# A change to a kernel

A Trainium2 kernel in raw Bass. Each change is traced through the code before it is run; then its result is given, and at the end why.

## The inputs

The reference program's inputs, by name, type and shape:

~~~text
dense_ctx: float32 [512, 16]
ids: int32 [512, 64]
tbl_0: float32 [1000, 16]
tbl_1: float32 [1250, 16]
tbl_2: float32 [125000, 16]
tbl_3: float32 [1000, 16]
tbl_4: float32 [12500, 16]
tbl_5: float32 [125000, 16]
tbl_6: float32 [1250, 16]
tbl_7: float32 [125000, 16]
tbl_8: float32 [125000, 16]
tbl_9: float32 [125000, 16]
tbl_10: float32 [12500, 16]
tbl_11: float32 [1000, 16]
tbl_12: float32 [125000, 16]
tbl_13: float32 [125000, 16]
tbl_14: float32 [125000, 16]
tbl_15: float32 [1000, 16]
tbl_16: float32 [12500, 16]
tbl_17: float32 [125000, 16]
tbl_18: float32 [1250, 16]
tbl_19: float32 [1250, 16]
tbl_20: float32 [1250, 16]
tbl_21: float32 [125000, 16]
tbl_22: float32 [1000, 16]
tbl_23: float32 [125000, 16]
tbl_24: float32 [125000, 16]
tbl_25: float32 [1250, 16]
tbl_26: float32 [125000, 16]
tbl_27: float32 [1250, 16]
tbl_28: float32 [1250, 16]
tbl_29: float32 [12500, 16]
tbl_30: float32 [12500, 16]
tbl_31: float32 [12500, 16]
tbl_32: float32 [12500, 16]
tbl_33: float32 [125000, 16]
tbl_34: float32 [12500, 16]
tbl_35: float32 [12500, 16]
tbl_36: float32 [1000, 16]
tbl_37: float32 [1250, 16]
tbl_38: float32 [1000, 16]
tbl_39: float32 [12500, 16]
tbl_40: float32 [1000, 16]
tbl_41: float32 [1250, 16]
tbl_42: float32 [1250, 16]
tbl_43: float32 [1000, 16]
tbl_44: float32 [1250, 16]
tbl_45: float32 [1250, 16]
tbl_46: float32 [12500, 16]
tbl_47: float32 [12500, 16]
tbl_48: float32 [1250, 16]
tbl_49: float32 [1000, 16]
tbl_50: float32 [1000, 16]
tbl_51: float32 [12500, 16]
tbl_52: float32 [12500, 16]
tbl_53: float32 [1000, 16]
tbl_54: float32 [1000, 16]
tbl_55: float32 [1000, 16]
tbl_56: float32 [1000, 16]
tbl_57: float32 [1250, 16]
tbl_58: float32 [1000, 16]
tbl_59: float32 [1000, 16]
tbl_60: float32 [1250, 16]
tbl_61: float32 [1250, 16]
tbl_62: float32 [1250, 16]
tbl_63: float32 [1250, 16]
W_top1: float32 [400, 512]
b_top1: float32 [512]
W_top2: float32 [512, 256]
b_top2: float32 [256]
W_top3: float32 [256, 1]
L0_rec_W0: float32 [128, 4096]
L0_rec_b0: float32 [128]
L0_rec_W1: float32 [128, 8192]
L0_rec_b1: float32 [128]
L0_rec_W2: float32 [128, 8192]
L0_rec_b2: float32 [128]
~~~

## The kernel

This version passes the check below. Parts that the changes do not touch are left out, as marked.

~~~python
from contextlib import ExitStack
import numpy as np
import concourse.bass as bass
from concourse import mybir
F32 = mybir.dt.float32
F32R = mybir.dt.float32r
I32 = mybir.dt.int32
ALU = mybir.AluOpType
ACT = mybir.ActivationFunctionType
AX = mybir.AxisListType
P = 128
BATCH, FIELDS, EMBED, HID, DENSE = 512, 64, 16, 128, 16
COLS = 512
CHUNK_B = COLS // EMBED
CHUNKS = BATCH // CHUNK_B
HALF_B = CHUNK_B // 2
SHIFTS = 8
PAIR_SHIFTS = 4
QUAD = 4
GROUP_B = P // EMBED
BLOCKS = CHUNK_B // GROUP_B
X0_ROWS = 3 * FIELDS
X1_ROWS = HID + SHIFTS
L2_GROUPS = SHIFTS * SHIFTS // QUAD // QUAD
GROUPS = 1 + L2_GROUPS
ALL_GROUPS = CHUNKS * GROUPS
SPLIT_UNITS = 3
L1_SPLIT = SPLIT_UNITS * QUAD
L2_SPLIT = L2_GROUPS * SPLIT_UNITS * QUAD
SPLIT_TILES = L1_SPLIT + L2_SPLIT
L1_PLAIN, L2_PLAIN = QUAD, L2_GROUPS * QUAD
Z_SLOT = {0: 0, 1: 1, 3: 2}
SPLIT_SLOT = {1: 0, 3: 1, 2: 2}
L1_PAIR = {1: 0, 0: 1, 2: 2, 3: 3}
COPIES = PAIR_SHIFTS + SHIFTS
LAND_SLOTS = 3
LANDED = 2 * 16
W2_PART = 16
F_BLOCK = 8
HALF_BLOCKS = FIELDS // F_BLOCK
GRAM_BLOCKS = 2 * HALF_BLOCKS
PLAIN_BLOCKS = W2_PART // F_BLOCK
TOP1, TOP2 = 512, 256
PIECE = COLS // HID
L1_PIECES, SPLIT_PIECES = L1_SPLIT // PIECE, SPLIT_TILES // PIECE
PLAIN_PIECES = (slice(0, COLS), slice(COLS, (L1_PLAIN + 1) * HID))
def piece(weights, k):
    return weights[:, k * PIECE:(k + 1) * PIECE, :].rearrange("p t o -> p (t o)")
def is_plain(k):
    return k % HALF_BLOCKS < PLAIN_BLOCKS
def splits_before(k):
    return sum(not is_plain(n) for n in range(k))
class Chunk:
    def __init__(self, n, r):
        self.n, self.r = n, r
        self.par = r % 2
    def plus(self, k):
        return Chunk(self.n, self.r + k)
    def is_(self, number):
        return isinstance(self.n, int) and 2 * self.n + self.r == number
    def count(self, per_chunk, more=0):
        if isinstance(self.n, int):
            return per_chunk * (2 * self.n + self.r) + more
        return self.n * (2 * per_chunk) + (per_chunk * self.r + more)
    def turn(self, per_turn, more=0):
        if isinstance(self.n, int):
            return per_turn * (self.n + self.r // 2) + more
        return self.n * per_turn + (per_turn * (self.r // 2) + more)
class Group:
    def __init__(self, chunk, j, k=None):
        self.chunk, self.j, self.k = chunk, j, k
        self.is_first = chunk.is_(0) and j == -1
    def count(self, per_group, more=0):
        return self.chunk.count(GROUPS * per_group, per_group * (1 + self.j) + more)
    def copies(self, more=0):
        return self.chunk.count(COPIES, PAIR_SHIFTS + self.k + more)
    def land_slot(self, n):
        return (PAIR_SHIFTS + self.k + n) % LAND_SLOTS
    def landed(self, n):
        return self.chunk.count(LANDED * COPIES // LAND_SLOTS, LANDED * ((PAIR_SHIFTS + self.k + n) // LAND_SLOTS + 1))
def layer1_group(c):
    if c.is_(0):
        return Group(c, -1, -PAIR_SHIFTS)
    if c.is_(1):
        return Group(c.plus(-1), 0, 0)
    return Group(c.plus(-1), 2, 4)
def layer2_group(c, i):
    if c.is_(0):
        return Group(c, i + 1, PAIR_SHIFTS + 2 * i)
    if i < 2 or c.is_(CHUNKS - 1):
        return Group(c, i, 2 * i)
    return Group(c, i + 1, PAIR_SHIFTS + 2 * i)
def build(nc, ids, field_info, tables, dense, w0a, w0b, w0a_split, w0b_split, w1, w1_split, w2, bias, wt1, wt1d, bt1, wt2, bt2, wt3, ident, mask, out):
    x0_scratch = nc.dram_tensor("x0_scratch", (CHUNKS, X0_ROWS, COLS), F32, kind="Internal").ap()
    x1_scratch = nc.dram_tensor("x1_scratch", (CHUNKS, X1_ROWS, COLS), F32, kind="Internal").ap()
    gram_scratch = nc.dram_tensor("gram_scratch", (HID, HALF_BLOCKS, 2 * CHUNKS, F_BLOCK * HALF_B), F32, kind="Internal").ap()
    with ExitStack() as ctx:
        def sb(name, shape, dt=F32):
            return ctx.enter_context(nc.sbuf_tensor(name, shape, dt))
        def ps(name, shape):
            return ctx.enter_context(nc.psum_tensor(name, shape, F32))
        def sem(name):
            return ctx.enter_context(nc.semaphore(name))
        def sb_twice(name, other, shape):
            with nc.sbuf_tensor(other, shape, F32) as whole:
                pass
            return ctx.enter_context(nc.sbuf_tensor(name, shape, F32R)), whole
        rows = sb("rows", [P, CHUNKS * HALF_B], I32)
        rows_chunk = sb("rows_chunk", [P, 2, HALF_B], I32)
        info_sb = sb("info_sb", [P, 3])
        bias_sb = sb("bias_sb", [P, 3])
        bias3_sb = sb("bias3_sb", [P, 1])
        w0_sb = sb("w0_sb", [P, L1_PLAIN + 1, HID])
        w1_sb = sb("w1_sb", [P, L2_PLAIN, HID])
        w_hi = sb("w_hi", [P, SPLIT_TILES, HID], F32R)
        w_lo, w_whole = sb_twice("w_lo", "w_whole", [P, SPLIT_TILES, HID])
        wt3_sb = sb("wt3_sb", [P, TOP2 // P])
        bt1_sb = sb("bt1_sb", [P, TOP1 // P])
        bt2_sb = sb("bt2_sb", [P, TOP2 // P])
        ident_sb = sb("ident_sb", [P, P])
        mask_sb = sb("mask_sb", [P, GROUP_B])
        emb = sb("emb", [P, 2, HALF_B * EMBED])
        x0_shift = sb("x0_shift", [P, 2, SHIFTS, COLS])
        land = sb("land", [P, LAND_SLOTS, COLS])
        z = sb("z", [P, len(Z_SLOT), QUAD, COLS])
        z_hi = sb("z_hi", [P, len(SPLIT_SLOT), QUAD, COLS], F32R)
        z_lo, z_lo_whole = sb_twice("z_lo", "z_lo_whole", [P, len(SPLIT_SLOT), QUAD, COLS])
        z_sq = sb("z_sq", [FIELDS, COLS])
        x1 = sb("x1", [P, COLS])
        x2 = sb("x2", [P, COLS])
        x2t = sb("x2t", [P, COLS])
        blocks = sb("blocks", [P, 2, GROUP_B, FIELDS])
        gram = sb("gram", [P, FIELDS, HALF_B])
        sums = sb("sums", [P, 3, BATCH])
        work = gram[:, :, :].rearrange("p f b -> p (f b)")
        ids_sb, ids_tmp, rows_f = (work[:, k * CHUNKS * HALF_B:(k + 1) * CHUNKS * HALF_B] for k in range(3))
        ids_sb = ids_sb.bitcast(I32)
        z_flat = z[:, :, :, :].rearrange("p a q n -> p (a q n)")
        w0b_split_stage = z_flat[:, 0:L1_SPLIT * HID].rearrange("p (t o) -> p t o", o=HID)
        w0b_split_flat = z_flat[:, 0:L1_SPLIT * HID]
        w0b_stage = z_flat[:, L1_SPLIT * HID:(L1_SPLIT + L1_PLAIN + 1) * HID]
        wt1_sb, wt1d_sb = x0_shift[:, 0, 0:3, :], x0_shift[0:DENSE, 0, 3, :]
        dense_sb = emb[0:DENSE, :, :].rearrange("p a n -> p (a n)")
        w2_first = x0_shift[:, 0, 4:8, :].rearrange("p k (t o) -> p (k t) o", o=HID)
        w2_parts = [w2_first] + [w_whole[:, k * W2_PART:(k + 1) * W2_PART, :] for k in range(3)]
        def gram_view(b):
            return b.rearrange("p q (h n) -> p (q h) n", h=CHUNKS // QUAD).rearrange("p c (f b) -> p c f b", f=F_BLOCK)
        gram_buffers = [gram_view(b) for b in (z[:, 0], z[:, 1], z[:, 2], x0_shift[:, 1, 0:QUAD], x0_shift[:, 1, QUAD:])]
        GRAM_BUFFERS = len(gram_buffers)
        gram_hi, gram_lo = ([gram_view(b[:, slot]) for slot in range(len(SPLIT_SLOT))] for b in (z_hi, z_lo))
        GRAM_SLOTS = len(gram_hi)
        wt2_sb = land[:, 0:2, :].rearrange("p a (h n) -> p (a h) n", h=2)
        h1, h2, y_sb = z[:, 2], z_lo_whole[:, 2], z_sq[0:1, :]
        acc1 = ps("acc1", [P, COLS])
        acc2 = ps("acc2", [P, COLS])
        operand = [ps("operand_even", [P, COLS]), ps("operand_odd", [P, COLS])]
        z_ps = ps("z_ps", [P, 2, COLS])
        turn_gram_ps = ps("turn_gram_ps", [P, COLS])
        x0t_ps = ps("x0t_ps", [P, 2 * BLOCKS, FIELDS])
        def stage_of(k):
            return stage[k if k < L1_PIECES else (k - L1_PIECES) % len(stage)]
        stage = [z_ps[:, 0, :], z_ps[:, 1, :], acc2[:, :], turn_gram_ps[:, :],
                 x0t_ps[:, :, :].rearrange("p b f -> p (b f)")]
        ids_in, const_in, w0_in, w1_in, w1_split_in, top_in = (sem(s) for s in ("ids_in", "const_in", "w0_in", "w1_in", "w1_split_in", "top_in"))
        wt2_in = sem("wt2_in")
        w2_in = [sem(f"w2_in_{k}") for k in range(FIELDS // W2_PART)]
        w2_rounded, w2_split = sem("w2_rounded"), sem("w2_split")
        gram_rounded, gram_split = sem("gram_rounded"), sem("gram_split")
        w_rounded, w_split = sem("w_rounded"), sem("w_split")
        w0_staged = sem("w0_staged")
        rows_step, rows_ready, rows_free, rows_copied, gather_begun = (
            sem(s) for s in ("rows_step", "rows_ready", "rows_free", "rows_copied", "gather_begun"))
        w0_summed = sem("w0_summed")
        gathered = [sem("gathered_even"), sem("gathered_odd")]
        x0_stored = [sem("x0_stored_even"), sem("x0_stored_odd")]
        x0_loaded = [sem("x0_loaded_even"), sem("x0_loaded_odd")]
        x0_rest_loaded = [sem("x0_rest_loaded_even"), sem("x0_rest_loaded_odd")]
        x1_stored, gram_stored = sem("x1_stored"), sem("gram_stored")
        landed = [sem(f"landed_{s}") for s in range(LAND_SLOTS)]
        copied, squared = sem("copied"), sem("squared")
        formed = sem("formed")
        halves_formed = sem("halves_formed")
        rounded = sem("rounded")
        halves_rounded = sem("halves_rounded")
        subtracted = sem("subtracted")
        halves_split = sem("halves_split")
        used = sem("used")
        half_used = sem("half_used")
        x2_turned, x0_turned, gram_done = (sem(s) for s in ("x2_turned", "x0_turned", "gram_done"))
        x1_ready, x2_ready, x2t_ready, gram_staged = (sem(s) for s in ("x1_ready", "x2_ready", "x2t_ready", "gram_staged"))
        sum1_ready, sum2_ready, sum3_ready, block_ready = (sem(s) for s in ("sum1_ready", "sum2_ready", "sum3_ready", "block_ready"))
        bias3_ready = sem("bias3_ready")
        gram_loaded = [sem(f"gram_loaded_{s}") for s in range(GRAM_BUFFERS)]
        gram_used, sp_passed = sem("gram_used"), sem("sp_passed")
        top1_done, top2_done, top3_done = sem("top1_done"), sem("top2_done"), sem("top3_done")
        h1_ready, h2_ready, y_ready, y_stored = sem("h1_ready"), sem("h2_ready"), sem("y_ready"), sem("y_stored")
        block = ctx.enter_context(nc.Block())
        @block.sync
        def _(sp):
            def at(*offsets):
                return [x if isinstance(x, int) else sp.compute_val(x) for x in offsets]
            def wait_all(*waits):
                for s, value in [(s, at(value)[0]) for s, value in waits]:
                    sp.wait_ge(s, value)
                sp.sem_inc(sp_passed, 1)
            sp.dma_start(ids_sb, ids).then_inc(ids_in, 16)
            sp.dma_start(info_sb[:, :], field_info).then_inc(ids_in, 16)
            sp.dma_start(w_whole[:, 0:L1_SPLIT, :], w0a_split).then_inc(w0_in, 16)
            sp.dma_start(w0b_split_stage, w0b_split).then_inc(w0_in, 16)
            sp.dma_start(w0_sb[:, :, :], w0a).then_inc(w0_in, 16)
            sp.dma_start(w0b_stage, w0b).then_inc(w0_in, 16)
            sp.dma_start(w_whole[:, L1_SPLIT:, :], w1_split).then_inc(w1_split_in, 16)
            for t, s in ((bias_sb, bias), (ident_sb, ident), (mask_sb, mask)):
                sp.dma_start(t[:, :], s).then_inc(const_in, 16)
            sp.dma_start(w1_sb[:, :, :], w1).then_inc(w1_in, 16)
            def store_x0(c):
                offsets = at(*(c.count(X0_ROWS * COLS, s * (COLS // 2)) for s in range(2)))
                wait_all((gathered[c.par], c.turn(16 * HALF_B, 16 * HALF_B)))
                for s in range(2):
                    src = emb[s * FIELDS:(s + 1) * FIELDS, c.par, :].rearrange("p (r n) -> p r n", r=1)
                    dst = bass.AP(x0_scratch.tensor, offsets[s],
                                  [[COLS, FIELDS], [FIELDS * COLS, 3], [1, COLS // 2]])
                    sp.dma_start(dst, src.to_broadcast([FIELDS, 3, COLS // 2])).then_inc(x0_stored[c.par], 16)
            def load_copies(c, first, end, loaded, *waits):
                offset, = at(c.count(X0_ROWS * COLS, first * SHIFTS * COLS))
                wait_all(*waits)
                sp.dma_start(x0_shift[:, c.par, first:end], bass.AP(
                    x0_scratch.tensor, offset,
                    [[COLS, P], [SHIFTS * COLS, end - first], [1, COLS]])).then_inc(loaded[c.par], 16)
            def load_x0(c):
                waits = [(x0_stored[c.par], c.turn(32, 32))]
                if not (c.is_(0) or c.is_(1)):
                    waits.append((halves_formed, Group(c.plus(-2), 4).count(2, 2)))
                load_copies(c, 1, 5, x0_loaded, *waits)
            def load_x0_rest(c):
                load_copies(c, 5, SHIFTS, x0_rest_loaded)
            def load_x0_base(c):
                if c.is_(0) or c.is_(1):
                    load_copies(c, 0, 1, x0_rest_loaded)
                else:
                    load_copies(c, 0, 1, x0_rest_loaded,
                                (x0_turned, c.count(1, -1)))
            def load_pair(c, m):
                g = layer1_group(c)
                offsets = at(*(c.count(X0_ROWS * COLS, (half * (FIELDS + PAIR_SHIFTS) + m) * COLS) for half in range(2)))
                slot = g.land_slot(m)
                waits = []
                if not (c.is_(0) and m < LAND_SLOTS):
                    waits.append((copied, g.copies(m - LAND_SLOTS + 1)))
                if m == LAND_SLOTS:
                    waits.append((squared, c.count(1, 1)))
                wait_all(*waits)
                for half in range(2):
                    sp.dma_start(land[half * FIELDS:(half + 1) * FIELDS, slot, :], bass.AP(
                        x0_scratch.tensor, offsets[half], [[COLS, FIELDS], [1, COLS]])).then_inc(landed[slot], 16)
            def store_x1(c):
                offsets = at(c.count(X1_ROWS * COLS), c.count(X1_ROWS * COLS, HID * COLS))
                wait_all((x1_ready, c.count(1, 1)))
                for offset, n in zip(offsets, (HID, SHIFTS)):
                    sp.dma_start(bass.AP(x1_scratch.tensor, offset, [[COLS, n], [1, COLS]]),
                                 x1[0:n, :]).then_inc(x1_stored, 16)
            def load_shift(c, i):
                g, n = layer2_group(c, i // 2), i % 2
                offset, = at(c.count(X1_ROWS * COLS, i * COLS))
                waits = [(copied, g.copies(n - LAND_SLOTS + 1))]
                if i == 0:
                    waits.append((x1_stored, c.count(32, 32)))
                wait_all(*waits)
                sp.dma_start(land[:, g.land_slot(n), :], bass.AP(
                    x1_scratch.tensor, offset, [[COLS, P], [1, COLS]])).then_inc(landed[g.land_slot(n)], LANDED)
            def store_gram(c, half):
                offset, = at(c.count(2 * F_BLOCK * HALF_B, half * F_BLOCK * HALF_B))
                wait_all((gram_staged, c.count(BLOCKS, 2 * half + 2)))
                sp.dma_start(bass.AP(gram_scratch.tensor, offset,
                                     [[2 * CHUNKS * FIELDS * HALF_B, HID], [2 * CHUNKS * F_BLOCK * HALF_B, HALF_BLOCKS],
                                      [1, F_BLOCK * HALF_B]]),
                             gram[:, :, :].rearrange("p (k f) b -> p k (f b)", f=F_BLOCK)).then_inc(gram_stored, 16)
            def round_(c, near_end=False):
                prev, nxt = c.plus(-1), c.plus(1)
                load_x0(nxt)
                load_x0_rest(nxt)
                load_pair(nxt, 0)
                load_pair(nxt, 1)
                load_x0_base(nxt)
                if not c.is_(1):
                    store_gram(c.plus(-2), 1)
                load_pair(nxt, 2)
                load_pair(nxt, 3)
                for i in range(4, SHIFTS):
                    load_shift(c, i)
                store_gram(prev, 0)
                store_x1(nxt)
                for i in range(LAND_SLOTS):
                    load_shift(nxt, i)
                load_shift(nxt, 3)
                if not near_end:
                    store_x0(c.plus(2))
            c0, c1 = Chunk(0, 0), Chunk(0, 1)
            store_x0(c0)
            sp.wait_ge(x0_stored[0], 32)
            load_pair(c0, 0)
            load_x0(c0)
            load_pair(c0, 1)
            load_pair(c0, 2)
            load_x0_rest(c0)
            load_x0_base(c0)
            load_pair(c0, 3)
            store_x0(c1)
            load_x0(c1)
            for m in range(PAIR_SHIFTS):
                load_pair(c1, m)
            load_x0_rest(c1)
            store_x1(c0)
            load_x0_base(c1)
            for i in range(5):
                load_shift(c0, i)
            store_x1(c1)
            for t, s in ((bt1_sb[:, :], bt1), (bt2_sb[:, :], bt2), (wt3_sb[:, :], wt3)):
                sp.dma_start(t, s).then_inc(top_in, 16)
            for i in range(5, SHIFTS):
                load_shift(c0, i)
            for i in range(4):
                load_shift(c1, i)
            store_x0(c0.plus(2))
            round_(c1)
            with sp.Fori(0, (CHUNKS - 4) // 2) as n:
                round_(Chunk(n, 2))
                round_(Chunk(n, 3))
            end = Chunk(0, CHUNKS - 1)
            round_(end.plus(-1), near_end=True)
            for par in range(2):
                sp.wait_ge(x0_stored[par], 16 * CHUNKS)
            sp.dma_start(dense_sb, dense).then_inc(top_in, 16)
            sp.wait_ge(halves_formed, Group(end.plus(-1), 4).count(2, 2))
            sp.wait_ge(x0_turned, CHUNKS - 1)
            sp.dma_start(wt1_sb, wt1).then_inc(top_in, 16)
            sp.dma_start(wt1d_sb, wt1d).then_inc(top_in, 16)
            sp.dma_start(w2_parts[0], w2[:, 0:W2_PART, :]).then_inc(w2_in[0], 16)
            def load_gram(k):
                half, fb = k // HALF_BLOCKS, k % HALF_BLOCKS
                sp.dma_start(gram_buffers[k % GRAM_BUFFERS].rearrange("p c f b -> p (c f b)"), bass.AP(
                    gram_scratch.tensor, (fb * 2 + half) * CHUNKS * F_BLOCK * HALF_B,
                    [[2 * CHUNKS * FIELDS * HALF_B, HID], [1, CHUNKS * F_BLOCK * HALF_B]],
                )).then_inc(gram_loaded[k % GRAM_BUFFERS], 16)
            def reload_gram(k):
                old = k - GRAM_BUFFERS
                if is_plain(old):
                    sp.wait_ge(gram_used, old + 1)
                else:
                    sp.wait_ge(gram_split, splits_before(old) + 1)
                load_gram(k)
            def load_w2(part, groups_used):
                sp.wait_ge(used, Group(end, groups_used).count(4))
                sp.dma_start(w2_parts[part], w2[:, part * W2_PART:(part + 1) * W2_PART, :]).then_inc(w2_in[part], 16)
            for i in range(4, SHIFTS - 1):
                load_shift(end, i)
            store_gram(end.plus(-2), 1)
            load_shift(end, SHIFTS - 1)
            load_w2(1, 1)
            load_w2(2, 2)
            store_gram(end.plus(-1), 0)
            load_w2(3, 3)
            sp.wait_ge(copied, CHUNKS * COPIES)
            sp.dma_start(wt2_sb, wt2).then_inc(wt2_in, 16)
            sp.wait_ge(gram_stored, 2 * 16 * (CHUNKS - 2))
            sp.wait_ge(used, QUAD * ALL_GROUPS)
            load_gram(0)
            store_gram(end.plus(-1), 1)
            load_gram(1)
            load_gram(2)
            store_gram(end, 0)
            sp.wait_ge(x0_turned, CHUNKS)
            load_gram(3)
            load_gram(4)
            reload_gram(5)
            reload_gram(6)
            store_gram(end, 1)
            reload_gram(7)
            sp.wait_ge(gram_stored, 2 * 16 * CHUNKS)
            for k in range(HALF_BLOCKS, GRAM_BLOCKS):
                reload_gram(k)
            sp.wait_ge(y_ready, 1)
            sp.dma_start(out.rearrange("b o -> o b"), y_sb).then_inc(y_stored, 16)
            sp.wait_ge(y_stored, 16)
            sp.wait_ge(x1_stored, 32 * CHUNKS)
        @block.gpsimd
        def _(pool):
            def begin_gathers(c):
                pool.wait_ge(rows_copied, c.count(1, 1))
                pool.sem_inc(gather_begun, 1)
            def gather(c, js):
                for j in js:
                    pool.indirect_dma_start(
                        out=emb[:, c.par, j * EMBED:(j + 1) * EMBED], out_offset=None, in_=tables,
                        in_offset=bass.IndirectOffsetOnAxis(ap=rows_chunk[:, c.par, j:j + 1], axis=0),
                    ).then_inc(gathered[c.par], 16)
            def low_part(g, pos):
                slot = SPLIT_SLOT[pos]
                pool.wait_ge(rounded, g.count(2, (pos + 1) // 2))
                pool.tensor_tensor(z_lo[:, slot], z[:, Z_SLOT[pos]], z_hi[:, slot].bitcast(F32),
                                   ALU.subtract).then_inc(subtracted, 1)
            def round_(c, look_up=True, groups=GROUPS):
                done = 0
                for j in range(groups):
                    for pos in (1, 3):
                        low_part(Group(c, j), pos)
                        if look_up and done == 0:
                            begin_gathers(c.plus(2))
                        if look_up:
                            upto = -(-HALF_B * (2 * j + pos // 2 + 1) // (2 * groups))
                            gather(c.plus(2), range(done, upto))
                            done = upto
            for c in (Chunk(0, 0), Chunk(0, 1)):
                begin_gathers(c)
                gather(c, range(HALF_B))
            low_part(layer1_group(Chunk(0, 0)), 3)
            with pool.Fori(0, (CHUNKS - 2) // 2) as n:
                round_(Chunk(n, 0))
                round_(Chunk(n, 1))
            round_(Chunk(0, CHUNKS - 2), look_up=False)
            round_(Chunk(0, CHUNKS - 1), look_up=False, groups=L2_GROUPS)
        @block.vector
        def _(dve):
            dve.wait_ge(ids_in, 32)
            for part, cols in enumerate((slice(0, 2 * HALF_B), slice(2 * HALF_B, CHUNKS * HALF_B))):
                step = 3 * part
                dve.tensor_scalar(ids_tmp[:, cols], ids_sb[:, cols], 0.0, info_sb[:, 0:1], ALU.is_lt, ALU.mult).then_inc(rows_step, 1)
                dve.wait_ge(rows_step, step + 1)
                dve.tensor_tensor(rows_f[:, cols], ids_tmp[:, cols], ids_sb[:, cols], ALU.add).then_inc(rows_step, 1)
                dve.wait_ge(rows_step, step + 2)
                dve.tensor_scalar(ids_tmp[:, cols], rows_f[:, cols], 0.0, info_sb[:, 1:2], ALU.max, ALU.min).then_inc(rows_step, 1)
                dve.wait_ge(rows_step, step + 3)
                dve.tensor_scalar(rows[:, cols], ids_tmp[:, cols], info_sb[:, 2:3], None, ALU.add).then_inc(rows_ready, 1)
            w0_flat = w0_sb[:, :, :].rearrange("p t o -> p (t o)")
            for k in range(L1_PIECES):
                dve.wait_ge(w0_staged, k + 1)
                dve.tensor_tensor(stage[k], piece(w_whole, k), stage[k], ALU.add).then_inc(w0_summed, 1)
            for k, cols in enumerate(PLAIN_PIECES):
                bank = stage[L1_PIECES + k][:, 0:cols.stop - cols.start]
                dve.wait_ge(w0_staged, L1_PIECES + k + 1)
                dve.tensor_tensor(w0_flat[:, cols], w0_flat[:, cols], bank, ALU.add).then_inc(w0_summed, 1)
            for k in range(SPLIT_PIECES):
                dve.wait_ge(w_rounded, k + 1)
                dve.tensor_tensor(piece(w_lo, k), stage_of(k), piece(w_hi, k).bitcast(F32),
                                  ALU.subtract).then_inc(w_split, 1)
            dve.wait_ge(const_in, 48)
            dve.tensor_scalar(bias3_sb[:, :], bias_sb[:, 2:3], float(EMBED), None, ALU.mult).then_inc(bias3_ready, 1)
            def times(bank, tiles, x0_tiles):
                return operand[bank][:, :].rearrange("p (q n) -> p q n", q=1).to_broadcast([P, tiles, COLS]), x0_tiles
            def form(g, pos, bank, x0_tiles):
                if not g.is_first:
                    if pos == 0:
                        dve.wait_ge(used, g.count(4, -3))
                    else:
                        dve.wait_ge(subtracted, g.count(2, -2 + (pos + 1) // 2))
                dve.tensor_tensor(z[:, Z_SLOT[pos]], *times(bank, QUAD, x0_tiles), ALU.mult).then_inc(formed, 1)
            def form_half(g, half, bank, x0_tiles):
                if not g.is_first or half:
                    dve.wait_ge(halves_split, g.count(2, half))
                dve.tensor_tensor(z_ps[:, :, :], *times(bank, 2, x0_tiles), ALU.mult).then_inc(halves_formed, 1)
            def split_half(g, half):
                dve.wait_ge(halves_rounded, g.count(2, half + 1))
                tiles = slice(2 * half, 2 * half + 2)
                dve.tensor_tensor(z_lo[:, SPLIT_SLOT[2], tiles], z_ps[:, :, :],
                                  z_hi[:, SPLIT_SLOT[2], tiles].bitcast(F32), ALU.subtract).then_inc(halves_split, 1)
            def layer1(c, pos, half=None):
                g, pair = layer1_group(c), L1_PAIR[pos]
                if half != 1:
                    dve.wait_ge(copied, g.copies(pair + 1))
                if pair == 0:
                    dve.wait_ge(x0_loaded[c.par], c.turn(16, 16))
                if half is None:
                    form(g, pos, pair % 2, x0_shift[:, c.par, 1:5])
                else:
                    form_half(g, half, pair % 2, x0_shift[:, c.par, 1 + 2 * half:3 + 2 * half])
            def layer2(c, i, pos, half=None):
                g = layer2_group(c, i)
                if pos in (1, 2) and half != 1:
                    dve.wait_ge(copied, g.copies(pos // 2 + 1))
                if i == 0 and pos == 1:
                    dve.wait_ge(x0_rest_loaded[c.par], c.turn(32, 32))
                tile = QUAD * (pos % 2)
                if half is None:
                    form(g, pos, pos // 2, x0_shift[:, c.par, tile:tile + QUAD])
                else:
                    form_half(g, half, pos // 2, x0_shift[:, c.par, tile + 2 * half:tile + 2 * half + 2])
            def form_block(c, b):
                if b == 0:
                    dve.wait_ge(x0_turned, c.count(1, 1))
                if not (c.is_(0) and b < 2):
                    dve.wait_ge(gram_done, c.count(BLOCKS, b - 1))
                dve.tensor_tensor(
                    blocks[:, b % 2], x0t_ps[:, b:b + 1, :].to_broadcast([P, GROUP_B, FIELDS]),
                    mask_sb[:, :].rearrange("p (b f) -> p b f", f=1).to_broadcast([P, GROUP_B, FIELDS]),
                    ALU.mult).then_inc(block_ready, 1)
            def sum1(c):
                dve.wait_ge(x1_ready, c.count(1, 1))
                dve.tensor_reduce(sums[:, 0, bass.ds(c.count(CHUNK_B), CHUNK_B)],
                                  x1[:, :].rearrange("p (b d) -> p b d", d=EMBED), AX.X, ALU.add).then_inc(sum1_ready, 1)
            def sum2(c):
                dve.wait_ge(x2_ready, c.count(1, 1))
                dve.tensor_reduce(sums[:, 1, bass.ds(c.count(CHUNK_B), CHUNK_B)],
                                  x2[:, :].rearrange("p (b d) -> p b d", d=EMBED), AX.X, ALU.add).then_inc(sum2_ready, 1)
            def layer2_middle(c, i):
                layer2(c, i, 2, half=0)
                layer2(c, i, 3)
                split_half(layer2_group(c, i), 0)
                layer2(c, i, 2, half=1)
            def layer1_middle(c):
                layer1(c, 2, half=0)
                layer1(c, 3)
                split_half(layer1_group(c), 0)
                layer1(c, 2, half=1)
            def round_(c):
                prev, nxt = c.plus(-1), c.plus(1)
                layer2_middle(c, 0)
                layer2(c, 1, 1)
                split_half(layer2_group(c, 0), 1)
                sum1(c)
                layer2(c, 1, 0)
                layer2_middle(c, 1)
                form_block(prev, 0)
                layer1(nxt, 1)
                split_half(layer2_group(c, 1), 1)
                sum2(prev)
                layer1(nxt, 0)
                form_block(prev, 1)
                layer1_middle(nxt)
                form_block(prev, 2)
                layer2(c, 2, 1)
                split_half(layer1_group(nxt), 1)
                layer2(c, 2, 0)
                layer2_middle(c, 2)
                layer2(c, 3, 1)
                split_half(layer2_group(c, 2), 1)
                layer2(c, 3, 0)
                layer2_middle(c, 3)
                form_block(prev, 3)
                layer2(nxt, 0, 1)
                split_half(layer2_group(c, 3), 1)
                layer2(nxt, 0, 0)
# ... lines 542 to 545 left out
            dve.wait_ge(rounded, 1)
            dve.tensor_tensor(z_lo[:, SPLIT_SLOT[1]], z[:, Z_SLOT[1]], z_hi[:, SPLIT_SLOT[1]].bitcast(F32),
                              ALU.subtract).then_inc(subtracted, 1)
            layer1_middle(c0)
            split_half(g0, 1)
# ... lines 551 to 593 left out
            def split_w2(part):
                tiles = slice((part - 1) * W2_PART, part * W2_PART)
                dve.wait_ge(w2_rounded, part)
                dve.tensor_tensor(w_lo[:, tiles, :], w_whole[:, tiles, :], w_hi[:, tiles, :].bitcast(F32),
                                  ALU.subtract).then_inc(w2_split, 1)
# ... lines 599 to 610 left out
        def _(act):
            def to_bank(g, n, bank, released=None):
                slot = g.land_slot(n)
                act.wait_ge(landed[slot], g.landed(n))
                if released is not None:
                    act.wait_ge(*released)
                act.activation(operand[bank][:, :], land[:, slot, :], ACT.Copy).then_inc(copied, 1)
            def released_by_layer2(g, bank):
                return (formed, g.count(3, 2)) if bank == 0 else (halves_formed, g.count(2, 2))
            def released_by_layer1(g, bank):
                return (halves_formed, g.count(2, 2)) if bank == 0 else (formed, g.count(3, 3))
            def take_rows(c):
                if c.is_(0) or c.is_(2):
                    act.wait_ge(rows_ready, 1 if c.is_(0) else 2)
                if not (c.is_(0) or c.is_(1)):
                    act.wait_ge(x0_stored[c.par], c.turn(32))
                    act.sem_inc(rows_free, 1)
                act.activation(rows_chunk[:, c.par, :], rows[:, bass.ds(c.count(HALF_B), HALF_B)], ACT.Copy).then_inc(rows_copied, 1)
            def round_unit(g, pos):
                act.wait_ge(formed, g.count(3, pos))
                if not g.is_first:
                    act.wait_ge(used, g.count(4, pos - 3))
                act.activation(z_hi[:, SPLIT_SLOT[pos]], z[:, Z_SLOT[pos]], ACT.Copy).then_inc(rounded, 1)
            def round_half(g, half):
                act.wait_ge(halves_formed, g.count(2, half + 1))
                if not g.is_first:
                    if half == 0:
                        act.wait_ge(half_used, g.count(1))
                    else:
                        act.wait_ge(used, g.count(4, -1))
                act.activation(z_hi[:, SPLIT_SLOT[2], 2 * half:2 * half + 2], z_ps[:, :, :], ACT.Copy).then_inc(halves_rounded, 1)
            def square(c):
                if not c.is_(0):
                    act.wait_ge(used, layer1_group(c.plus(-1)).count(4, 1))
                act.activation(z_sq[:, :], land[0:FIELDS, layer1_group(c).land_slot(0), :], ACT.Square).then_inc(squared, 1)
            def take_x1(c):
                act.wait_ge(used, layer1_group(c).count(4, 4))
                if not c.is_(0):
                    act.wait_ge(x1_stored, c.count(32))
                    act.wait_ge(sum1_ready, c.count(1))
                act.activation(x1[:, :], acc1[:, :], ACT.Identity, bias=bias_sb[:, 0:1]).then_inc(x1_ready, 1)
            def take_x2(c):
                act.wait_ge(used, layer2_group(c, 3).count(4, 4))
                if not c.is_(0):
                    act.wait_ge(sum2_ready, c.count(1))
                    act.wait_ge(x2_turned, c.count(1))
                act.activation(x2[:, :], acc2[:, :], ACT.Identity, bias=bias_sb[:, 1:2]).then_inc(x2_ready, 1)
            def take_x2t(c):
                act.wait_ge(x2_turned, c.count(1, 1))
                if not c.is_(0):
                    act.wait_ge(gram_done, c.count(BLOCKS))
                act.activation(x2t[:, :], turn_gram_ps[:, :], ACT.Copy).then_inc(x2t_ready, 1)
            def take_gram(c, b):
                act.wait_ge(gram_done, c.count(BLOCKS, b + 1))
                if b % 2 == 0 and not (c.is_(0) and b == 0):
                    act.wait_ge(gram_stored, c.count(32, 16 * (b // 2)))
                act.activation(gram[:, :, b % 2 * GROUP_B:(b % 2 + 1) * GROUP_B].rearrange("p f b -> p b f"),
                               turn_gram_ps[:, :].rearrange("p (b f) -> p b f", f=FIELDS), ACT.Copy).then_inc(gram_staged, 1)
            def round_(c, look_up=True):
                prev, nxt = c.plus(-1), c.plus(1)
                a, b, m, d, e, f = (layer2_group(c, 0), layer2_group(c, 1), layer1_group(nxt),
                                    layer2_group(c, 2), layer2_group(c, 3), layer2_group(nxt, 0))
                to_bank(b, 0, 0, released_by_layer2(a, 0))
                if look_up:
                    take_rows(c.plus(2))
                round_half(a, 0)
                take_x2(prev)
                round_unit(a, 3)
                if not c.is_(1):
                    take_gram(c.plus(-2), 3)
                round_half(a, 1)
                to_bank(b, 1, 1, released_by_layer2(a, 1))
                round_unit(b, 1)
                to_bank(m, 0, 0, released_by_layer2(b, 0))
                round_half(b, 0)
                take_x2t(prev)
                round_unit(b, 3)
                square(nxt)
                round_half(b, 1)
                to_bank(m, 1, 1, released_by_layer2(b, 1))
                to_bank(m, 2, 0, (formed, m.count(3, 1)))
                round_unit(m, 1)
                to_bank(m, 3, 1, (formed, m.count(3, 2)))
                round_half(m, 0)
                take_gram(prev, 0)
                round_unit(m, 3)
                to_bank(d, 0, 0, released_by_layer1(m, 0))
                round_half(m, 1)
                to_bank(d, 1, 1, released_by_layer1(m, 1))
                round_unit(d, 1)
                to_bank(e, 0, 0, released_by_layer2(d, 0))
                round_half(d, 0)
                round_unit(d, 3)
                take_x1(nxt)
                take_gram(prev, 1)
                round_half(d, 1)
                to_bank(e, 1, 1, released_by_layer2(d, 1))
                round_unit(e, 1)
                round_half(e, 0)
                to_bank(f, 0, 0, released_by_layer2(e, 0))
                round_unit(e, 3)
                take_gram(prev, 2)
                round_half(e, 1)
                to_bank(f, 1, 1, released_by_layer2(e, 1))
                round_unit(f, 1)
# ... lines 716 to 777 left out
            prev = end.plus(-1)
            round_(prev, look_up=False)
            for i in range(L2_GROUPS):
                g = layer2_group(end, i)
# ... lines 782 to 803 left out
            def round_w2(part):
                tiles = slice((part - 1) * W2_PART, part * W2_PART)
                act.wait_ge(w2_in[part], 16)
                act.activation(w_hi[:, tiles, :], w_whole[:, tiles, :], ACT.Copy).then_inc(w2_rounded, 1)
            def round_gram(k):
                if is_plain(k):
                    return
                n = splits_before(k)
                act.wait_ge(gram_loaded[k % GRAM_BUFFERS], 16 * (k // GRAM_BUFFERS + 1))
                if n >= GRAM_SLOTS:
                    act.wait_ge(gram_used, 1 + [j for j in range(k) if not is_plain(j)][n - GRAM_SLOTS])
                act.activation(gram_hi[n % GRAM_SLOTS], gram_buffers[k % GRAM_BUFFERS], ACT.Copy).then_inc(gram_rounded, 1)
# ... lines 816 to 840 left out
        def _(pe):
            def float_unit(g, acc, weights, tile0, start=False):
                pe.wait_ge(formed, g.count(3, 2))
                for q in range(QUAD):
                    mm = pe.matmul(acc[:, :], weights[:, tile0 + q, :], z[:, Z_SLOT[0], q, :], start=start and q == 0, stop=False)
                mm.then_inc(used, 1)
            def split_tile(acc, tile, slot, q, stop):
                for n, (w, zz) in enumerate(((w_hi, z_hi), (w_hi, z_lo), (w_lo, z_hi))):
                    mm = pe.matmul(acc[:, :], w[:, tile, :], zz[:, slot, q, :], start=False, stop=stop and n == 2)
                return mm
            def split_unit(g, pos, acc, tile0, stop=False):
                pe.wait_ge(subtracted, g.count(2, (pos + 1) // 2))
                for q in range(QUAD):
                    mm = split_tile(acc, tile0 + q, SPLIT_SLOT[pos], q, stop and q == QUAD - 1)
                mm.then_inc(used, 1)
            def halves_unit(g, acc, tile0):
                for half, done in enumerate((half_used, used)):
                    pe.wait_ge(halves_split, g.count(2, half + 1))
                    for q in (2 * half, 2 * half + 1):
                        mm = split_tile(acc, tile0 + q, SPLIT_SLOT[2], q, False)
                    mm.then_inc(done, 1)
            def layer1(c):
                g = layer1_group(c)
                pe.wait_ge(squared, c.count(1, 1))
                if not c.is_(0):
                    pe.wait_ge(x1_ready, c.count(1))
                pe.matmul(acc1[:, :], w0_sb[0:FIELDS, L1_PLAIN, :], z_sq[:, :], start=True, stop=False)
                float_unit(g, acc1, w0_sb, 0)
                split_unit(g, 1, acc1, 0)
                halves_unit(g, acc1, QUAD)
                split_unit(g, 3, acc1, 2 * QUAD, stop=True)
# ... lines 872 to 885 left out
            def turn_x0(c):
                for b in range(BLOCKS):
                    t = pe.transpose(x0t_ps[:, b, :], x0_shift[0:FIELDS, c.par, 0, b * P:(b + 1) * P],
                                     ident_sb[0:FIELDS, 0:FIELDS])
                t.then_inc(x0_turned, 1)
            def turn_x2(c):
                if not c.is_(0):
                    pe.wait_ge(gram_staged, c.count(BLOCKS))
                pe.wait_ge(x2_ready, c.count(1, 1))
                for b in range(BLOCKS):
                    t = pe.transpose(turn_gram_ps[:, b * P:(b + 1) * P], x2[:, b * P:(b + 1) * P], ident_sb[:, :])
                t.then_inc(x2_turned, 1)
            def gram_of(c, b):
                if b == 0:
                    pe.wait_ge(x2t_ready, c.count(1, 1))
                else:
                    pe.wait_ge(gram_staged, c.count(BLOCKS, b))
                pe.wait_ge(block_ready, c.count(BLOCKS, b + 1))
                pe.matmul(turn_gram_ps[:, :], x2t[:, b * P:(b + 1) * P],
                          blocks[:, b % 2].rearrange("p b f -> p (b f)"), start=True, stop=True).then_inc(gram_done, 1)
            def round_(c, last=False):
                prev = c.plus(-1)
                layer2(c, 0, (0, 1))
                turn_x2(prev)
                layer2(c, 0, (2, 3))
                layer2(c, 1, (0,))
                gram_of(prev, 0)
                layer2(c, 1, (1, 2, 3))
                if not last:
                    layer1(c.plus(1))
                layer2(c, 2, (0,))
                gram_of(prev, 1)
                layer2(c, 2, (1, 2, 3))
                layer2(c, 3, (0,))
                gram_of(prev, 2)
                layer2(c, 3, (1, 2, 3))
                turn_x0(c)
                gram_of(prev, 3)
# ... lines 924 to 929 left out
            pe.wait_ge(w_split, SPLIT_PIECES)
            pe.wait_ge(const_in, 48)
            for i in range(L2_GROUPS):
                layer2(c0, i, range(QUAD))
            turn_x0(c0)
            round_(c0.plus(1))
            with pe.Fori(0, (CHUNKS - 4) // 2) as n:
                round_(Chunk(n, 2))
                round_(Chunk(n, 3))
            end = Chunk(0, CHUNKS - 1)
            round_(end.plus(-1))
            round_(end, last=True)
            top_banks = (acc1[:, :], operand[0][:, :], operand[1][:, :], z_ps[:, 0, :])
            def top1_begin(m):
                pe.matmul(top_banks[m], wt1d_sb[:, m * P:(m + 1) * P], dense_sb, start=True, stop=False)
                pe.matmul(top_banks[m], wt1_sb[:, 0, m * P:(m + 1) * P], sums[:, 0, :], start=False, stop=False)
            pe.wait_ge(top_in, 6 * 16)
            pe.wait_ge(sum1_ready, CHUNKS)
            pe.wait_ge(halves_split, 2 * ALL_GROUPS)
            half_b = BATCH // 2
            def layer3(k):
                half, fb = k // HALF_BLOCKS, k % HALF_BLOCKS
                acc = z_ps[:, 1, half * half_b:(half + 1) * half_b]
                first, last = fb == 0, fb == HALF_BLOCKS - 1
                if is_plain(k):
                    pe.wait_ge(gram_loaded[k % GRAM_BUFFERS], 16 * (k // GRAM_BUFFERS + 1))
                    pe.wait_ge(w2_in[0], 16)
                    for f in range(F_BLOCK):
                        mm = pe.matmul(acc, w2_parts[0][:, fb * F_BLOCK + f, :], gram_buffers[k % GRAM_BUFFERS][:, :, f, :],
                                       start=first and f == 0, stop=False)
                else:
                    n = splits_before(k)
                    slot = n % GRAM_SLOTS
                    pe.wait_ge(gram_split, n + 1)
                    pe.wait_ge(w2_split, fb * F_BLOCK // W2_PART)
                    for f in range(F_BLOCK):
                        tile = (fb - PLAIN_BLOCKS) * F_BLOCK + f
                        for m, (w, g) in enumerate(((w_hi, gram_hi), (w_hi, gram_lo), (w_lo, gram_hi))):
                            mm = pe.matmul(acc, w[:, tile, :], g[slot][:, :, f, :], start=False,
                                           stop=last and f == F_BLOCK - 1 and m == 2)
                mm.then_inc(gram_used, 1)
            top1_begin(0)
            turn_x2(end)
            top1_begin(1)
            gram_of(end, 0)
            top1_begin(2)
            gram_of(end, 1)
            top1_begin(3)
            layer3(0)
            gram_of(end, 2)
            layer3(1)
            gram_of(end, 3)
            pe.wait_ge(sum2_ready, CHUNKS)
            for m in range(TOP1 // P):
                pe.matmul(top_banks[m], wt1_sb[:, 1, m * P:(m + 1) * P], sums[:, 1, :], start=False, stop=False)
            for k in range(2, GRAM_BLOCKS):
                layer3(k)
            pe.wait_ge(sum3_ready, 1)
            for m in range(TOP1 // P):
                pe.matmul(top_banks[m], wt1_sb[:, 2, m * P:(m + 1) * P], sums[:, 2, :],
                          start=False, stop=True).then_inc(top1_done, 1)
            pe.wait_ge(wt2_in, 16)
            for m, bank in enumerate((turn_gram_ps[:, :], x0t_ps[:, :, :].rearrange("p b f -> p (b f)"))):
                for k in range(TOP1 // P):
                    if m == 0:
                        pe.wait_ge(h1_ready, k + 1)
                    mm = pe.matmul(bank, wt2_sb[:, k, m * P:(m + 1) * P], h1[:, k, :],
                                   start=k == 0, stop=k == TOP1 // P - 1)
                mm.then_inc(top2_done, 1)
            for k in range(TOP2 // P):
                pe.wait_ge(h2_ready, k + 1)
                mm = pe.matmul(acc2[0:1, :], wt3_sb[:, k:k + 1], h2[:, k, :], start=k == 0, stop=k == TOP2 // P - 1)
            mm.then_inc(top3_done, 1)
def shift_rows():
    p, i, k = np.meshgrid(np.arange(P), np.arange(SHIFTS), np.arange(SHIFTS), indexing="ij")
    return ((p + i) % HID) * FIELDS + (p + SHIFTS * k) % FIELDS
def pair_fields():
    p, m, k = np.meshgrid(np.arange(P), np.arange(PAIR_SHIFTS), np.arange(1, 5), indexing="ij")
    f = (p + m + PAIR_SHIFTS * (p >= FIELDS)) % FIELDS
    g = (p + SHIFTS * k) % FIELDS
    return f.reshape(P, 16), g.reshape(P, 16)
def kernel(**inputs):
    import concourse.bacc as bacc
    from concourse.bass_utils import run_bass_kernel_spmd as run
    a = {k: np.asarray(v) for k, v in inputs.items()}
    table_list = [a[f"tbl_{f}"] for f in range(FIELDS)]
    sizes = np.array([t.shape[0] for t in table_list])
    first_row = np.concatenate([[0], np.cumsum(sizes)[:-1]])
    info = np.tile(np.stack([sizes, sizes - 1, first_row], axis=1), (2, 1)).astype(np.float32)
    ids = a["ids"].reshape(CHUNKS, 2, HALF_B, FIELDS).transpose(1, 3, 0, 2).reshape(P, CHUNKS * HALF_B)
    w0 = a["L0_rec_W0"]
    f, g = pair_fields()
    once = (f - g) % FIELDS == FIELDS // 2
    pairs = w0[:, f * FIELDS + g].transpose(1, 2, 0).reshape(P, 1, QUAD, QUAD * HID)
    pairs_turned = w0[:, g * FIELDS + f].transpose(1, 2, 0)
    pairs_turned[once] = 0
    pairs_turned = pairs_turned.reshape(P, 1, QUAD, QUAD * HID)
    squares = np.zeros((P, HID), np.float32)
    squares[0:FIELDS] = w0[:, np.arange(FIELDS) * (FIELDS + 1)].T
    w1 = a["L0_rec_W1"][:, shift_rows().reshape(P, -1)].transpose(1, 2, 0).reshape(P, L2_GROUPS, QUAD, QUAD * HID)
    w2 = a["L0_rec_W2"].reshape(HID, HID, FIELDS).transpose(1, 2, 0)
    arrays = {
        "ids": ids, "field_info": info, "tables": np.concatenate(table_list, axis=0), "dense": a["dense_ctx"].T,
        "w0a": np.concatenate([pairs[:, :, 1].reshape(P, -1), squares], axis=1).reshape(P, L1_PLAIN + 1, HID),
        "w0b": np.concatenate([pairs_turned[:, :, 1].reshape(P, -1), np.zeros_like(squares)], axis=1),
        "w0a_split": pairs[:, :, [0, 2, 3]].reshape(P, L1_SPLIT, HID), "w0b_split": pairs_turned[:, :, [0, 2, 3]].reshape(P, L1_SPLIT, HID),
        "w1": w1[:, :, 0].reshape(P, L2_PLAIN, HID), "w1_split": w1[:, :, 1:].reshape(P, L2_SPLIT, HID), "w2": w2,
        "bias": np.stack([a["L0_rec_b0"], a["L0_rec_b1"], a["L0_rec_b2"]], axis=1),
        "wt1": a["W_top1"][0:3 * HID].reshape(3, P, TOP1).transpose(1, 0, 2), "wt1d": a["W_top1"][3 * HID:],
        "bt1": a["b_top1"].reshape(TOP1 // P, P).T, "wt2": a["W_top2"].reshape(TOP1 // P, P, TOP2).transpose(1, 0, 2),
        "bt2": a["b_top2"].reshape(TOP2 // P, P).T, "wt3": a["W_top3"].reshape(TOP2 // P, P).T,
        "ident": np.eye(P, dtype=np.float32),
        "mask": (np.arange(P)[:, None] // EMBED == np.arange(GROUP_B)[None, :]).astype(np.float32),
    }
    arrays = {k: np.ascontiguousarray(v) for k, v in arrays.items()}
    nc = bacc.Bacc("TRN2", target_bir_lowering=False, num_devices=1)
    aps = {k: nc.dram_tensor(f"in_{k}", v.shape, mybir.dt.from_np(v.dtype), kind="ExternalInput").ap()
           for k, v in arrays.items()}
    out = nc.dram_tensor("out_y", (BATCH, 1), F32, kind="ExternalOutput").ap()
    build(nc, out=out, **aps)
    got = run(nc, [{f"in_{k}": v for k, v in arrays.items()}], core_ids=[0])
    return got.results[0]["out_y"]
~~~

## The check

Each version is built for the chip and then run in the instruction-level simulator with its race detector on. The run must end, and the outputs must be finite and agree with the reference within bounds. A version can fail by a data race, a semaphore race, a deadlock, NaN or inf, wrong values, a read of memory that it has not written, or a refusal by the build. The simulator fills memory that was never written with NaN and refuses most reads of bytes that still belong to an earlier tile. The race detector takes semaphore waits and drains, with what follows from them, as order. Queue order serves between TensorE's matmuls and transposes, except in the row-tile case below; on another engine it does not order a compute instruction's write after an earlier compute instruction's read, whatever the distance. It also counts as data races, when nothing orders them, two engines on one PSUM bank and 32-partition quadrant, reads included; two matmuls from different row tiles of one tiling mode into one bank and quadrant; and two Pool instructions in which different Q7 cores both read or both write the same 16 partitions, the cores being counted from each operand's start partition. A wait on an engine's compute instruction covers its earlier compute instructions. Most reads of SBUF or PSUM bytes last written under another tensor's name are refused, padding included.

## Change 1, to the kernel above

~~~diff
--- before.py
+++ after.py
@@ -194,6 +194,7 @@
         gram_used, sp_passed = sem("gram_used"), sem("sp_passed")
         top1_done, top2_done, top3_done = sem("top1_done"), sem("top2_done"), sem("top3_done")
         h1_ready, h2_ready, y_ready, y_stored = sem("h1_ready"), sem("h2_ready"), sem("y_ready"), sem("y_stored")
+        sem_acc = sem('acc_done')
         block = ctx.enter_context(nc.Block())
         @block.sync
         def _(sp):
@@ -385,6 +386,9 @@
             sp.wait_ge(x1_stored, 32 * CHUNKS)
         @block.gpsimd
         def _(pool):
+            acc_done = sem_acc
+            pool.dma_start(z_lo[:, 0].bitcast(F32), z_hi[:, 0].bitcast(F32), accum_op=ALU.add).then_inc(acc_done, 16)
+            pool.wait_ge(acc_done, 16)
             def begin_gathers(c):
                 pool.wait_ge(rows_copied, c.count(1, 1))
                 pool.sem_inc(gather_begun, 1)
~~~

### Trace

1. Hunk by hunk.
- Hunk 1 adds `sem_acc = sem('acc_done')`, one more semaphore. No buffer or bank is touched.
- Hunk 2 puts three lines at the head of the gpsimd block. They are an alias, a DMA with source `z_hi[:, 0].bitcast(F32)`, destination `z_lo[:, 0].bitcast(F32)` and `accum_op=ALU.add`, incrementing by 16, and `pool.wait_ge(acc_done, 16)`. It touches slot 0 of `z_hi` and slot 0 of `z_lo`, each [128, 4, 512] fp32, which is 8 KiB per partition.

2. Is the semaphore count exceeded? The printed list holds well under a hundred names: about 20 single input, weight and row semaphores, 8 for the x0 and gather pairs, 4 `w2_in`, 3 `landed`, 5 `gram_loaded` and roughly 35 others. The core has 256, of which some are reserved, so one more fits. `acc_done` has one increment of 16 and one wait for 16, so no second increment can meet that wait, and the wait cannot hang if the DMA completes.

3. Is the operation legal on this queue? The Trainium skill's DMA page ties accumulate during DMA to the software generator, that is GpSimd, and the issuer is `pool`. Both views are fp32 after the bitcast, so no cast arises. Both are in SBUF, and partitions come from dim 0. Source and destination are different tensors, each element is named once, and 128 partitions with 2 KiB or 8 KiB runs give few descriptors. The form `z_hi[:, slot].bitcast(F32)` already occurs in `low_part`. The same bitcast on `z_lo` changes only the dtype at equal width. No refusal follows from the printed lines.

4. Does the DMA race with a later writer of `z_hi` slot 0? The writer is `round_unit(g, 1)`, whose first call skips the `used` wait because of `is_first` and waits only for `formed`. Following the chain back: `formed` comes from `form`, behind `copied`, which ACT increments after `landed`. `load_pair(c0, 0)` raises `landed` after `x0_stored[0] >= 32`, and `store_x0(c0)` waits `gathered[0]` for 16·HALF_B = 256. Those 256 come from `gather(c0, range(16))`, issued by Pool after `pool.wait_ge(acc_done, 16)`. The full 16 means all data has landed. So the first ACT write is ordered after the DMA.

5. And `z_lo` slot 0? The first printed writer is DVE: `dve.wait_ge(rounded, 1)` followed by `z_lo[:, SPLIT_SLOT[1]]`, with SPLIT_SLOT[1] = 0. It hangs on the same chain through `rounded`. Later Pool writes in `low_part(..., 1)` come after the wait on the same queue. PE reads follow `subtracted`. No race is found here, and no cycle either: the DMA itself waits on nothing.

6. Who writes the source before the DMA reads it? It is the first instruction of the Pool stream, with no wait in front. `z_hi` is allocated by `sb("z_hi", ...)` and written only by ACT: `round_unit`, `round_half`, and the gram rounding at the end. By step 4, ACT's first `round_unit` write of slot 0 cannot happen until after the DMA has finished. The initial loads go to `work`, `info_sb`, `w_whole`, `z_flat` (tensor `z`), `w0_sb`, `w1_sb` and constants; none lands in `z_hi`. Some ACT lines are left out (716 to 777), and they do not show; for the ordered forming path, however, the data they would round is produced only after `gathered`. On the printed lines the source bytes are never written at that time.

7. Who writes the destination? An accumulating DMA reads its destination before writing it, by the Trainium skill's DMA page. `z_lo` slot 0 also has no earlier writer. Its other name `z_lo_whole` is used printed only as `h2`, slot 2, at the very end. So both reads of the add are of unwritten bytes, on every schedule: 2 x 8 KiB per partition.

8. Could it be harmless? The sum would be NaN + NaN put into `z_lo` slot 0, and DVE overwrites the whole slot before PE reads it, so the output values would be unaffected. That would rescue the result only if the read itself went unnoticed. The check counts a read of memory the version has not written as a failure, and the NaN also exists on the way.

9. Ranking. Ordering and legality close (steps 3 to 5). The certain fault is the unwritten read at the first Pool instruction, met before any gather. It should be reported as a read of unwritten memory; a report as NaN on the way is the nearest alternative, and a silent overwrite with a pass is the smaller chance.

Verdict before the run: it reads memory that it has not written, or goes out of bounds (chance of passing: 10 in 100).

### Result

The version read memory that it had not written, or went out of bounds.

~~~text
RuntimeError: Attempt to read data for sbuf tensor z_lo (id: 27) accessed memory that's uninitialized
~~~

## Trying a fix

Steps 6 and 7 found it: the message names `z_lo` (id 27), the accumulate's destination, and `z_hi` is just as unwritten. A repair must fill slot 0 of both before the DMA; `z[:, 2]`, clear of the weight staging, can supply fp32 zeros.

~~~diff
--- before.py
+++ after.py
@@ -196,4 +196,5 @@
         h1_ready, h2_ready, y_ready, y_stored = sem("h1_ready"), sem("h2_ready"), sem("y_ready"), sem("y_stored")
         sem_acc = sem('acc_done')
+        acc_zeroed = sem('acc_zeroed')
         block = ctx.enter_context(nc.Block())
         @block.sync
@@ -388,4 +389,9 @@
         def _(pool):
             acc_done = sem_acc
+            pool.memset(z[:, 2], 0.0).then_inc(acc_zeroed, 1)
+            pool.wait_ge(acc_zeroed, 1)
+            for t in (z_hi, z_lo):
+                pool.tensor_tensor(t[:, 0], z[:, 2], z[:, 2], ALU.subtract).then_inc(acc_zeroed, 1)
+            pool.wait_ge(acc_zeroed, 3)
             pool.dma_start(z_lo[:, 0].bitcast(F32), z_hi[:, 0].bitcast(F32), accum_op=ALU.add).then_inc(acc_done, 16)
             pool.wait_ge(acc_done, 16)
~~~

The wait for 3 covers the memset and both subtractions, so the add reads zeros on both sides. Staging ends at column 2176 of `z_flat`, below slot 2 at 4096, and later writers of all three slots follow `gathered`. The subtraction writes F32R as `low_part` does. The remaining risks are a left-out early use of these slots and a fault of the accumulating DMA that the first message hid. Chance of passing: 85 in 100.

The patched version passed the check.

The run confirms that writing both slots first satisfies the check; it was not run on a chip, and zeroing `z_hi` or `z_lo` alone was not tested. The patch cures the fault for the check and keeps the whole accumulate, though its sum is still overwritten unused. It puts three Pool instructions and two waits ahead of the gathers. Direct fp32 memsets of both slots would be another way. The try's "must" is too strict, since the DMA could instead be issued after the last use of both slots. Neither was tested.

## Why change 1 failed

The check's refusal of unwritten reads decides the case; that an accumulating DMA also reads its destination comes from the Trainium skill's DMA page. Before the change, readers of these slots came behind the engines that filled them, through `rounded` and `subtracted`, and in the gram stage through `gram_rounded` for DVE and `gram_split` for PE.

By the code, a chip should not be harmed (not run): the DMA has landed before DVE overwrites all of `z_lo` slot 0 and ACT all of `z_hi` slot 0, and PE reads them only after `subtracted`.

On a chip. Only the checker objects to this; by the code and the pages no harm to the result on a chip follows (not run).

The trace in hindsight. Step 7 decided it, and it holds, as do the orderings of steps 4 and 5. The recounts agree: a slot is 4·512·4 = 8192 bytes per partition, the wait in `store_x0(c0)` is for 256, and the semaphores before the change number 73, below the 256 on the core, of which some are reserved.

The result settles step 9's doubt between an unwritten read, NaN on the way and a silent overwrite. Step 6 named unwritten `z_hi` as well; the patched version fills both slots, so no run tested that source alone. Step 6 leaned partly on left-out ACT lines. The `gathered` chain carries it for the forming path only, so that `z_hi` is unwritten, which the try takes over, rests on the printed lines; for `z_lo` the message shows it.

To carry over. When a DMA with `accum_op` is added, look for a completed earlier write of its destination as well as its source, because the accumulate reads both. A later full overwrite, ordered after the DMA and before the next reader, protects the result but does not satisfy a check on unwritten reads.
